# A change to a kernel

A Trainium2 kernel in raw Bass. Each change is traced through the code before it is run; then its result is given, and at the end why.

## The inputs

From the reference program:

~~~python
kernel_name = 'mk_lm_tower_d2_tok_ids256_r4_93718d'
~~~

The reference program's inputs, by name, type and shape:

~~~text
x: int32 [32, 512]
L0_tok_freq_bands: float32 [32]
L0_tok_w1: float32 [64, 128]
L0_tok_b1: float32 [128]
L0_tok_gamma: float32 [128]
L0_tok_beta: float32 [128]
L0_tok_w2: float32 [128, 64]
L0_tok_b2: float32 [64]
L0_attn_w_qkv: float32 [64, 192]
L0_attn_b_qkv: float32 [192]
L0_attn_w_proj: float32 [64, 64]
L0_attn_b_proj: float32 [64]
L0_ffn_router_w: float32 [8, 64]
L0_ffn_w1: float32 [8, 64, 64]
L0_ffn_b1: float32 [8, 64]
L0_ffn_w2: float32 [8, 64, 64]
L0_ffn_b2: float32 [8, 64]
L1_attn_Wqkv: float32 [64, 192]
L1_attn_bqkv: float32 [192]
L1_ffn_Wr: float32 [64, 8]
L1_ffn_br: float32 [8]
L1_ffn_W1: float32 [8, 64, 64]
L1_ffn_b1: float32 [8, 64]
L1_ffn_g1: float32 [8, 64]
L1_ffn_be1: float32 [8, 64]
L1_ffn_m1: float32 [8, 64]
L1_ffn_v1: float32 [8, 64]
L1_ffn_W2: float32 [8, 64, 64]
L1_ffn_b2: float32 [8, 64]
L1_ffn_g2: float32 [8, 64]
L1_ffn_be2: float32 [8, 64]
L1_ffn_m2: float32 [8, 64]
L1_ffn_v2: float32 [8, 64]
L1_ffn_Wo: float32 [8, 64, 64]
L1_ffn_bo: float32 [8, 64]
~~~

## The kernel

This version passes the check below. Parts that the changes do not touch are left out, as marked.

~~~python
from contextlib import ExitStack
import numpy as np
import concourse.bass as bass
from concourse import mybir
F32 = mybir.dt.float32
F32R = mybir.dt.float32r
BF16 = mybir.dt.bfloat16
I32 = mybir.dt.int32
ALU = mybir.AluOpType
ACT = mybir.ActivationFunctionType
AX = mybir.AxisListType.X
NB, T, D = 32, 512, 64
NP = NB // 2
HID = 2 * D
NF = D // 2
NE = 8
EP = NE // 2
NH, DH = 8, 8
KW, DIL = 31, 2
TG = T // DIL
QT = 32
NT = TG // QT
WIN = 64
# ... lines 24 to 27 left out
def window_start(t):
    return min(max(t * QT - KW // 2, 0), TG - WIN)
# ... lines 30 to 38 left out
def constants():
# ... lines 40 to 55 left out
    for half in range(2):
        for r in range(128):
            p = half * 128 + r
            first = min(max(p - KW // 2, 0), TG - KW) - window_start(p // QT)
# ... lines 60 to 69 left out
        for part in range(2):
# ... lines 71 to 76 left out
def allocate(nc, ctx):
    s = Buffers()
    def sb(name, shape, dt=F32):
        return ctx.enter_context(nc.sbuf_tensor(name, shape, dt))
    s.const = sb("const", [128, CONST_COLS])
# ... lines 82 to 91 left out
    s.a0_w = sb("a0_w", [128, 3, 128])
# ... lines 93 to 122 left out
def const(s, name, rows=128):
    at, n = CONST_AT[name]
    return s.const[0:rows, at:at + n]
def col(s, name, k=0):
    return s.cols[:, COLS[name] + k:COLS[name] + k + 1]
# ... lines 128 to 131 left out
def prepare(nc, s, a):
    with ExitStack() as ctx:
        def sb(name, shape, dt=F32):
            return ctx.enter_context(nc.sbuf_tensor(name, shape, dt))
        def sem(name):
            return ctx.enter_context(nc.semaphore(name))
# ... lines 138 to 158 left out
        ps = [ctx.enter_context(nc.psum_tensor(f"prep_ps{n}", [128, 512], F32)) for n in range(6)]
# ... lines 160 to 166 left out
        half = [lo, up]
# ... lines 168 to 215 left out
        def _(sp):
            sp.dma_start(x_in[:], a["x"]).then_inc(x_loaded, 16)
            sp.dma_start(s.const[:], a["const"]).then_inc(const_loaded, 16)
# ... lines 219 to 232 left out
        def _(te):
            te.wait_ge(const_loaded, 16)
            te.wait_ge(dve, 1)
            for c in range(4):
                nc.tensor.transpose(ps[0][:, c * NB:(c + 1) * NB], signal[:, c * 128:(c + 1) * 128],
                                    const(s, "ident", NB)[:, 0:NB]).then_inc(pe, 1)
# ... lines 239 to 244 left out
            nc.tensor.transpose(ps[2][:, 0:NB], sincos[:].rearrange("p a b -> p (a b)"),
                                const(s, "ident", NB)[:, 0:NB]).then_inc(pe, 1)
            nc.tensor.transpose(ps[3][0:NF, 0:NB], mag[:], const(s, "ident", NB)[:, 0:NB]).then_inc(pe, 1)
            te.wait_ge(dve, 21)
            nc.tensor.matmul(ps[4][:, 0:NB], w1m[:], mag_t[:], start=True, stop=True).then_inc(pe, 1)
            te.wait_ge(loaded, 16 * len(loads))
            nc.tensor.matmul(ps[5][:, 0:1], s.a0_wp[:], col(s, "a0_bv"), start=True, stop=True).then_inc(pe, 1)
        @block.vector
        def _(ve):
            n = [0]
            def step(ins):
                ins.then_inc(dve, 1)
# ... lines 257 to 298 left out
            wm = const(s, "winmask").rearrange("p (a w) -> p a w", a=2)
            for hf in range(2):
                step(v.tensor_copy(s.winmask[:, hf, :, :], wm[:, hf, :].unsqueeze(1).broadcast_to([128, NH, WIN])))
            step(v.tensor_copy(s.ident_b[:], const(s, "ident")))
            ve.wait_ge(pe, 12)
            step(v.tensor_tensor(col(s, "a0_bp"), ps[5][:, 0:1], col(s, "a0_bp"), ALU.add))
            def split(high, low, whole):
                step(v.tensor_copy(high, whole))
                step(v.tensor_tensor(low, whole, high.bitcast(F32), ALU.subtract))
# ... lines 308 to 313 left out
            step(v.tensor_scalar(bn[:, 0, :], cols4(s, "f1_v1"), BN_EPS, None, ALU.add))
            step(v.tensor_scalar(bn[:, 1, :], cols4(s, "f1_v2"), BN_EPS, None, ALU.add))
            step(v.tensor_scalar(v2row[:], v2row[:], BN_EPS, None, ALU.add))
# ... lines 317 to 320 left out
            for k in range(2):
                m = f"{k + 1}"
                step(v.tensor_tensor(cols4(s, "f1_g" + m), cols4(s, "f1_g" + m), bn[:, k, :], ALU.mult))
                step(v.tensor_tensor(bn[:, 2 + k, :], cols4(s, "f1_b" + m), cols4(s, "f1_m" + m), ALU.subtract))
                step(v.tensor_tensor(bn[:, 2 + k, :], bn[:, 2 + k, :], cols4(s, "f1_g" + m), ALU.mult))
                step(v.tensor_tensor(cols4(s, "f1_be" + m), cols4(s, "f1_be" + m), bn[:, 2 + k, :], ALU.add))
            step(v.tensor_tensor(g2row[:], g2row[:], v2row[:], ALU.mult))
            step(v.tensor_tensor(s.f1_w2[:].rearrange("p a b -> p (a b)"), s.f1_w2[:].rearrange("p a b -> p (a b)"), g2row[:], ALU.mult))
            for ep in range(EP):
                for c in range(2):
                    step(v.scalar_tensor_tensor(out=s.f1_wdup[:, ep, c, :], in0=s.f1_wo[:, ep, :], scalar=s.cols[:, COLS["f1_be2"] + ep:COLS["f1_be2"] + ep + 1],
                                                in1=bo[:, ep, :], op0=ALU.mult, op1=ALU.add))
            step(v.tensor_scalar(cols4(s, "f1_be2"), cols4(s, "f1_be2"), -1.0, None, ALU.mult))
# ... lines 334 to 337 left out
CREDITS = 16
def done(n):
    return n + (1 + CREDITS)
def give_credits(eng, *semaphores):
    for sem in semaphores:
        eng.sem_inc(sem, CREDITS)
def row(t, n):
    return t[:, bass.ds(n, 1), :].rearrange("p a b -> p (a b)")
class Step:
    def __init__(self, turn, offset, unroll):
        self.turn, self.offset, self.unroll = turn, offset, unroll
        self.n = turn * unroll + offset
        self.k = offset % unroll
    def of(self, size):
        return self.turn * (self.unroll // size) + self.offset // size
def staggered(eng, count, unroll, *stages):
    most = max(lead for lead, _ in stages)
    for n in range(-most, 0):
        for lead, stage in stages:
            if n + lead >= 0:
                stage(Step(0, n + lead, unroll))
    turns = count // unroll - 1
    with eng.Fori(0, turns) as turn:
        for k in range(unroll):
            for lead, stage in stages:
                stage(Step(turn, k + lead, unroll))
    for k in range(unroll):
        for lead, stage in stages:
            if k + lead < unroll:
                stage(Step(turns, k + lead, unroll))
def pool_copy(nc, s, out, in_):
    ones = s.one[:] if len(in_.shape) == 2 else s.one[:].unsqueeze(2)
    return nc.gpsimd.tensor_tensor(out, in_, ones.broadcast_to(in_.shape), ALU.mult)
def spectral_norm(nc, s):
    with ExitStack() as ctx:
        def sb(name, shape, dt=F32):
            return [ctx.enter_context(nc.sbuf_tensor(f"sn_{name}{k}", shape, dt)) for k in range(4)]
        def ps(name):
            return [ctx.enter_context(nc.psum_tensor(f"sn_{name}{k}", [128, T], F32)) for k in range(4)]
        def sem(name):
            return ctx.enter_context(nc.semaphore("sn_" + name))
        wh, wl = sb("wh", [128, HID], F32R), sb("wl", [128, HID], F32R)
        sq, ln, rstd = sb("sq", [128, T]), sb("ln", [128, T]), sb("rstd", [128, T])
        hid, var = ps("hid"), ps("var")
# ... lines 382 to 384 left out
        def _(pool):
            give_credits(pool, s_wh)
            def weights(at):
# ... lines 388 to 391 left out
                nc.gpsimd.tensor_tensor(wh[k][:], s.w1s[:], phase.broadcast_to([128, HID]), ALU.mult).then_inc(s_wh, 1)
            staggered(nc.gpsimd, NB, 4, (0, weights))
        @block.tensor
        def _(te):
            give_credits(te, s_hid, s_var)
# ... lines 397 to 402 left out
            def variance(at):
                n, k = at.n, at.k
                te.wait_ge(s_sq, done(n))
                te.wait_ge(s_ln, done(n - 4))
                nc.tensor.matmul(var[k][:], const(s, "mean128"), sq[k][:], start=True, stop=True).then_inc(s_var, 1)
            staggered(nc.tensor, NB, 4, (1, variance), (3, hidden))
        @block.scalar
        def _(sc):
            sc.preload_act_table_set("natural_log_exp_and_others")
            give_credits(sc, s_sq, s_ln, s_rstd)
            def squares(at):
                n, k = at.n, at.k
                sc.wait_ge(s_hid, done(n))
                sc.wait_ge(s_var, done(n - 4))
                nc.scalar.activation(sq[k][:], hid[k][:], ACT.Square, bias=s.tok_bias[:, bass.ds(n, 1)]).then_inc(s_sq, 1)
            def logarithm(at):
                n, k = at.n, at.k
                sc.wait_ge(s_var, done(n))
                sc.wait_ge(s_rstd, done(n - 4))
                nc.scalar.activation(ln[k][:], var[k][:], ACT.Ln, bias=s.eps[:]).then_inc(s_ln, 1)
            def root(at):
                n, k = at.n, at.k
                sc.wait_ge(s_ln, done(n))
                sc.wait_ge(s_z, done(n - 4))
                nc.scalar.activation(rstd[k][:], ln[k][:], ACT.Exp, scale=-0.5).then_inc(s_rstd, 1)
            staggered(nc.scalar, NB, 4, (2, squares), (1, logarithm), (0, root))
        @block.vector
        def _(ve):
            give_credits(ve, s_z, s_wl)
            def low(at):
                n, k = at.n, at.k
                ve.wait_ge(s_wh, done(n))
                ve.wait_ge(s_hid, done(n - 4))
                nc.vector.scalar_tensor_tensor(out=wl[k][:], in0=s.w1s[:], scalar=s.phase[:, bass.ds(n, 1)], in1=wh[k][:].bitcast(F32),
                                               op0=ALU.mult, op1=ALU.subtract).then_inc(s_wl, 1)
            def normalise(at):
                n, k = at.n, at.k
# ... lines 440 to 446 stand in the diff
        y = [ctx.enter_context(nc.psum_tensor(f"to_y{k}", [128, T], F32)) for k in range(4)]
        s_g, s_y, s_h = [ctx.enter_context(nc.semaphore("to_" + x)) for x in ("g", "y", "h")]
        block = ctx.enter_context(nc.Block())
        @block.scalar
        def _(sc):
            give_credits(sc, s_g)
            def gelu(at):
                sc.wait_ge(s_y, done(at.n - 4))
                nc.scalar.activation(g[at.k][:], s.z[:, bass.ds(at.n * 2, 2), :], ACT.Gelu, scale=col(s, "gamma"),
                                     bias=col(s, "beta")).then_inc(s_g, 1)
            staggered(nc.scalar, NP, 4, (0, gelu))
        @block.tensor
        def _(te):
            give_credits(te, s_y)
            def product(at):
                te.wait_ge(s_g, done(at.n))
                te.wait_ge(s_h, done(at.n - 4))
                nc.tensor.matmul(y[at.k][0:64, :], s.tok_w2[:], g[at.k][:, 0, :], start=True, stop=True)
                nc.tensor.matmul(y[at.k][64:128, :], s.tok_w2[:], g[at.k][:, 1, :], start=True, stop=True).then_inc(s_y, 1)
            staggered(nc.tensor, NP, 4, (0, product))
        @block.vector
        def _(ve):
            give_credits(ve, s_h)
            def bias(at):
                ve.wait_ge(s_y, done(at.n))
                nc.vector.tensor_scalar(row(s.h, at.n), y[at.k][:], col(s, "tok_b2"), None, ALU.add).then_inc(s_h, 1)
            staggered(nc.vector, NP, 4, (0, bias))
def layer_norm(nc, s, tag, features=False):
    with ExitStack() as ctx:
        def sb(name):
            return [ctx.enter_context(nc.sbuf_tensor(f"{tag}_{name}{k}", [128, T], F32)) for k in range(4)]
        sq, ln, rstd = sb("sq"), sb("ln"), sb("rstd")
        cen, var = [[ctx.enter_context(nc.psum_tensor(f"{tag}_{x}{k}", [128, T], F32)) for k in range(4)] for x in ("cen", "var")]
        s_cen, s_sq, s_var, s_ln, s_rstd, s_z, s_feat = [ctx.enter_context(nc.semaphore(f"{tag}_s_{x}"))
                                                         for x in ("cen", "sq", "var", "ln", "rstd", "z", "feat")]
        block = ctx.enter_context(nc.Block())
        @block.tensor
        def _(te):
            give_credits(te, s_cen, s_var)
            def centre(at):
                te.wait_ge(s_z, done(at.n - 4))
                nc.tensor.matmul(cen[at.k][:], const(s, "center"), row(s.h, at.n), start=True, stop=True).then_inc(s_cen, 1)
            def variance(at):
                te.wait_ge(s_sq, done(at.n))
                te.wait_ge(s_ln, done(at.n - 4))
                nc.tensor.matmul(var[at.k][:], const(s, "mean64"), sq[at.k][:], start=True, stop=True).then_inc(s_var, 1)
            staggered(nc.tensor, NP, 4, (1, variance), (3, centre))
        @block.scalar
        def _(sc):
            sc.preload_act_table_set("natural_log_exp_and_others")
            give_credits(sc, s_sq, s_ln, s_rstd)
# ... lines 498 to 501 left out
            def logarithm(at):
                sc.wait_ge(s_var, done(at.n))
                sc.wait_ge(s_rstd, done(at.n - 4))
                nc.scalar.activation(ln[at.k][:], var[at.k][:], ACT.Ln, bias=s.eps[:]).then_inc(s_ln, 1)
            def root(at):
                sc.wait_ge(s_ln, done(at.n))
                sc.wait_ge(s_z, done(at.n - 4))
                nc.scalar.activation(rstd[at.k][:], ln[at.k][:], ACT.Exp, scale=-0.5).then_inc(s_rstd, 1)
            staggered(nc.scalar, NP, 4, (2, squares), (1, logarithm), (0, root))
        @block.vector
        def _(ve):
            give_credits(ve, s_z)
            def normalise(at):
                ve.wait_ge(s_rstd, done(at.n))
                nc.vector.tensor_tensor(row(s.z, at.n), cen[at.k][:], rstd[at.k][:], ALU.mult).then_inc(s_z, 1)
            staggered(nc.vector, NP, 4, (0, normalise))
        @block.gpsimd
        def _(pool):
            if features:
                give_credits(pool, s_feat)
                def add(at):
                    pool.wait_ge(s_z, done(at.n))
                    pool.wait_ge(s_feat, done(at.n - 1))
                    nc.gpsimd.tensor_tensor(s.feat[:], s.feat[:], row(s.z, at.n), ALU.add).then_inc(s_feat, 1)
                staggered(nc.gpsimd, NP, 4, (0, add))
def neighbourhood_attention(nc, s):
    with ExitStack() as ctx:
        def sb(name, shape, dt=F32, n=2):
            return [ctx.enter_context(nc.sbuf_tensor(f"na_{name}{k}", shape, dt)) for k in range(n)]
        def ps(name, n=1):
            return [ctx.enter_context(nc.psum_tensor(f"na_{name}{k}", [128, 512], F32)) for k in range(n)]
        def sem(name):
            return ctx.enter_context(nc.semaphore("na_" + name))
        zt = sb("zt", [128, T])
        q = sb("q", [128, 2, 2, TG])
        kk = sb("k", [128, 2, TG])
        kblk = [s.z[:, NP + NH * k:NP + NH * k + NH, :].rearrange("p h (two t) -> p h two t", two=2) for k in range(2)]
        v = sb("v", [128, 2 * NT, 2, NH // 2, 18])
        diff, e = sb("diff", [128, NH * WIN]), sb("e", [128, NH * WIN])
        rowmax = sb("rowmax", [128, NH])
        et = sb("et", [128, NH // 2, 128])
# ... lines 543 to 557 stand in the diff
            for t in q:
                nc.gpsimd.memset(t[:], 0.0).then_inc(s_zero, 1)
            for t in v:
                nc.gpsimd.memset(t[:], 0.0).then_inc(s_zero, 1)
            pool.wait_ge(s_zero, 4)
            for t in v:
                nc.gpsimd.tensor_tensor(t[:, :, :, :, 16:18].rearrange("p a b c d -> p (a b c) d"),
                                        t[:, :, :, :, 16:18].rearrange("p a b c d -> p (a b c) d"),
                                        const(s, "vmask")[:, 16:18].unsqueeze(1).broadcast_to([128, 2 * NT * NH, 2]), ALU.add).then_inc(s_zero, 1)
            give_credits(pool, s_zt)
# ... lines 568 to 574 stand in the diff
        def _(te):
# ... lines 576 to 598 stand in the diff
                par, half, b = group(at)
                te.wait_ge(s_diff, done(at.n - 2))
                if at.k % 8 == 0:
                    te.wait_ge(s_k, done(at.of(8)))
                bank = p_s[at.k % 2]
                nc.tensor.matmul(bank[:, 0:NH * WIN], s.ident_b[:], s.winmask[:, half, :, :], start=True, stop=False, skip_group_check=True)
                for c in range(4):
                    t = 4 * half + c
                    w = window_start(t)
                    mm = nc.tensor.matmul(bank[QT * c:QT * c + QT, 0:NH * WIN], q[at.k // 8][:, b, par, t * QT:t * QT + QT],
                                          kblk[at.k // 8][:, :, par, w:w + WIN], start=False, stop=True, skip_group_check=True)
                mm.then_inc(s_score, 1)
            def transposes(at):
                te.wait_ge(s_e, done(at.n))
                te.wait_ge(s_etd, done(at.n - 2))
                for c in range(NH // 2):
                    mm = nc.tensor.transpose(p_t[at.k % 2][0:2 * WIN, c * 128:c * 128 + 128],
                                             e[at.k % 2][:, c * 2 * WIN:(c + 1) * 2 * WIN], const(s, "ident"))
                mm.then_inc(s_et, 1)
# ... lines 618 to 656 stand in the diff
                nc.scalar.activation(e[at.k % 2][:], diff[at.k % 2][:], ACT.Exp, scale=float(DH) ** -0.5).then_inc(s_e, 1)
            def fetch(at):
                sc.wait_ge(s_et, done(at.n))
                sc.wait_ge(s_o, done(at.n - 2))
                nc.scalar.activation(et[at.k % 2][0:2 * WIN, :, :].rearrange("p a b -> p (a b)"), p_t[at.k % 2][0:2 * WIN, :], ACT.Copy).then_inc(s_etd, 1)
            def fetch_output(at):
                if at.k % 2 == 1:
                    par, half, _ = group(at)
                    sc.wait_ge(s_ot, done(at.of(2)))
# ... lines 666 to 693 stand in the diff
                    if part == 5:
                        ins.then_inc(s_k, 1)
            def maximum(at):
                ve.wait_ge(s_score, done(at.n))
                sc_ = p_s[at.k % 2][:, 0:NH * WIN].rearrange("p (h w) -> p h w", h=NH)
                nc.vector.tensor_reduce(rowmax[at.k % 2][:], sc_, AX, ALU.max).then_inc(s_max, 1)
                ve.wait_ge(s_max, done(at.n))
                ve.wait_ge(s_e, done(at.n - 2))
                nc.vector.tensor_tensor(diff[at.k % 2][:].rearrange("p (h w) -> p h w", h=NH), sc_,
                                        rowmax[at.k % 2][:].unsqueeze(2).broadcast_to([128, NH, WIN]), ALU.subtract).then_inc(s_diff, 1)
# ... lines 704 to 710 stand in the diff
                nc.vector.tensor_tensor(on[at.k // 2 % 2][:, b, :].rearrange("p (c h d) -> p c h d", c=NH // 2, h=2),
                                        o[:, :, 0:16].rearrange("p c (h d) -> p c h d", h=2),
                                        rden[at.k % 2][:].unsqueeze(3).broadcast_to([128, NH // 2, 2, DH]), ALU.mult).then_inc(s_on, 1)
            def residual(at):
                if at.k % 8 == 7:
                    i = at.of(8)
                    ve.wait_ge(s_out, done(i))
# ... lines 718 to 724 stand in the diff
            return ctx.enter_context(nc.sbuf_tensor("ro_" + name, shape, dt))
        groups = NP * 4 * 2
        zt = [sb(f"zt{k}", [128, T]) for k in range(4)]
        logits, best, masked, picked, other = [sb(x, [128, groups, NE]) for x in ("logits", "best", "masked", "picked", "other")]
        first, second, top, total = [sb(x, [128, groups]) for x in ("first", "second", "top", "total")]
        p_l = [ctx.enter_context(nc.psum_tensor(f"ro_p{k}", [128, 4, 128], F32)) for k in range(4)]
        s_zt, s_l, s_ld, s_v, s_e = [ctx.enter_context(nc.semaphore("ro_" + x)) for x in ("s_zt", "s_l", "s_ld", "s_v", "s_e")]
        block = ctx.enter_context(nc.Block())
        def wide(t):
            return t[:].unsqueeze(2).broadcast_to([128, groups, NE])
        @block.gpsimd
        def _(pool):
            give_credits(pool, s_zt)
            def copy(at):
                pool.wait_ge(s_l, done(at.n - 4))
                pool_copy(nc, s, zt[at.k][:], row(s.z, at.n)).then_inc(s_zt, 1)
            staggered(nc.gpsimd, NP, 4, (0, copy))
        @block.tensor
        def _(te):
            give_credits(te, s_l)
            def product(at):
                te.wait_ge(s_zt, done(at.n))
                te.wait_ge(s_ld, done(at.n - 4))
                for c in range(4):
                    mm = nc.tensor.matmul(p_l[at.k][:, c, :], zt[at.k][:, c * 128:c * 128 + 128], s.moe_wr[:], start=True, stop=True)
                mm.then_inc(s_l, 1)
            staggered(nc.tensor, NP, 4, (0, product))
        @block.scalar
        def _(sc):
            sc.preload_act_table_set("natural_log_exp_and_others")
            sc.wait_ge(s_v, 11)
            nc.scalar.activation(masked[:], masked[:], ACT.Exp).then_inc(s_e, 1)
        @block.vector
        def _(ve):
            give_credits(ve, s_ld)
            all_logits = logits[:].rearrange("p (i g) e -> p i (g e)", i=NP)
            def fetch(at):
                ve.wait_ge(s_l, done(at.n))
                nc.vector.tensor_copy(row(all_logits, at.n).rearrange("p (c n) -> p c n", c=4), p_l[at.k][:, :, 0:2 * NE]).then_inc(s_ld, 1)
            staggered(nc.vector, NP, 4, (0, fetch))
            ve.wait_ge(s_ld, done(NP - 1))
            n = [0]
            def step(ins):
                ins.then_inc(s_v, 1)
# ... lines 769 to 771 left out
            rank = const(s, "rank").unsqueeze(1).broadcast_to([128, groups, NE])
            step(v.tensor_reduce(first[:], logits[:], AX, ALU.max))
            step(v.tensor_tensor(best[:], logits[:], wide(first), ALU.is_equal))
            step(v.tensor_tensor(best[:], best[:], rank, ALU.mult))
            step(v.tensor_reduce(top[:], best[:], AX, ALU.max))
            step(v.tensor_tensor(best[:], best[:], wide(top), ALU.is_equal))
            step(v.scalar_tensor_tensor(out=masked[:], in0=best[:], scalar=-3.0e38, in1=logits[:], op0=ALU.mult, op1=ALU.add))
            step(v.tensor_reduce(second[:], masked[:], AX, ALU.max))
            step(v.tensor_tensor(picked[:], masked[:], wide(second), ALU.is_equal))
            step(v.tensor_tensor(picked[:], picked[:], rank, ALU.mult))
            step(v.tensor_reduce(top[:], picked[:], AX, ALU.max))
            step(v.tensor_tensor(masked[:], logits[:], wide(first), ALU.subtract))
            step(v.tensor_tensor(picked[:], picked[:], wide(top), ALU.is_equal))
            step(v.tensor_tensor(picked[:], picked[:], best[:], ALU.add))
            ve.wait_ge(s_e, 1)
            step(v.tensor_tensor(other[:], picked[:], masked[:], ALU.mult))
            step(v.tensor_reduce(total[:], other[:], AX, ALU.add))
            step(v.reciprocal(total[:], total[:]))
            step(v.tensor_tensor(other[:], other[:], wide(total), ALU.mult))
# ... lines 791 to 793 left out
def stack_high(nc, s, zs, zrow):
    return pool_copy(nc, s, zs[:], zrow.unsqueeze(1).broadcast_to([128, 2, T]))
# ... lines 796 to 798 left out
def mixture_of_experts(nc, s):
    with ExitStack() as ctx:
        def sb(name, shape, dt=F32, n=2):
            return [ctx.enter_context(nc.sbuf_tensor(f"me_{name}{k}", shape, dt)) for k in range(n)]
        def ps(name, n=2):
            return [ctx.enter_context(nc.psum_tensor(f"me_{name}{k}", [128, T], F32)) for k in range(n)]
# ... lines 805 to 807 left out
        p_1, p_c, p_y, p_t = ps("p1"), ps("pc"), ps("py"), ps("pt", 1)[0]
        s_zero, s_ctin, s_high, s_low, s_hz, s_t, s_ct, s_w1, s_c, s_g, s_gw, s_w2, s_h = [
            ctx.enter_context(nc.semaphore("me_" + x)) for x in ("zero", "ctin", "high", "low", "hz", "t", "ct", "w1", "c", "g", "gw", "w2", "h")]
# ... lines 811 to 814 left out
        def _(pool):
            for t in ct:
                nc.gpsimd.memset(t[:].bitcast(F32), 0.0).then_inc(s_zero, 1)
            give_credits(pool, s_ctin, s_high, s_hz)
            def prepare(at):
                if at.k % 8 == 0:
                    i, k = at.of(8), at.k // 8
# ... lines 822 to 825 left out
                    nc.gpsimd.tensor_tensor(row(s.h, i), row(s.h, i), row(s.z, i), ALU.add).then_inc(s_hz, 1)
            staggered(nc.gpsimd, 8 * NP, 16, (0, prepare))
        @block.tensor
        def _(te):
            give_credits(te, s_t, s_w1, s_c, s_w2)
            te.wait_ge(s_zero, 2)
            def turn(at):
                if at.k % 8 == 0:
                    i = at.of(8)
                    te.wait_ge(s_ctin, done(i))
                    te.wait_ge(s_ct, done(i - 1))
                    for c in range(4):
                        mm = nc.tensor.transpose(p_t[0:4 * NE, c * 128:c * 128 + 128], ct_in[at.k // 8][:, c * 4 * NE:(c + 1) * 4 * NE], const(s, "ident"))
                    mm.then_inc(s_t, 1)
            def first(at):
                b, ep = where(at)
                if at.k % 8 == 0:
                    te.wait_ge(s_low, done(at.of(8)))
# ... lines 844 to 847 left out
            def spread(at):
                b, ep = where(at)
                if at.k % 8 == 0:
                    te.wait_ge(s_ct, done(at.of(8)))
                te.wait_ge(s_gw, done(at.n - 2))
                nc.tensor.matmul(p_c[at.k % 2][:], s.pick[:, b, ep, :], ct[at.k // 8][:], start=True, stop=True).then_inc(s_c, 1)
            def bias(at):
                if at.k % 8 == 0:
                    te.wait_ge(s_h, done(at.of(8) - 2))
# ... lines 857 to 864 left out
            staggered(nc.tensor, 8 * NP, 16, (4, first), (3, spread), (2, bias), (1, second), (10, turn))
        @block.scalar
        def _(sc):
            give_credits(sc, s_ct, s_g)
            def gelu(at):
# ... lines 870 to 872 left out
                nc.scalar.activation(g[at.k % 4][:], p_1[at.k % 2][:], ACT.Gelu, bias=col(s, "moe_b1", ep)).then_inc(s_g, 1)
            def fetch(at):
                if at.k % 8 == 0:
                    sc.wait_ge(s_t, done(at.of(8)))
                    sc.wait_ge(s_c, done(at.n - 9))
                    sc.wait_ge(s_w2, done(at.n - 9))
                    nc.scalar.activation(ct[at.k // 8][0:4 * NE, :], p_t[0:4 * NE, :], ACT.Copy).then_inc(s_ct, 1)
# ... lines 880 to 882 left out
        def _(ve):
            give_credits(ve, s_low, s_gw, s_h)
            def low(at):
# ... lines 886 to 890 left out
            def weigh(at):
# ... lines 892 to 894 left out
                nc.vector.tensor_tensor(gw[at.k % 4][:], p_c[at.k % 2][:], g[at.k % 4][:], ALU.mult).then_inc(s_gw, 1)
            def residual(at):
                if at.k % 8 == 7:
# ... lines 898 to 900 left out
                    nc.vector.tensor_tensor(row(s.h, i), p_y[at.k // 8][:], row(s.h, i), ALU.add).then_inc(s_h, 1)
            staggered(nc.vector, 8 * NP, 16, (2, weigh), (0, residual), (12, low))
def decayed_attention(nc, s):
    with ExitStack() as ctx:
        def sb(name, shape, dt=F32, n=4):
            return [ctx.enter_context(nc.sbuf_tensor(f"da_{name}{k}", shape, dt)) for k in range(n)]
        def ps(name, n=1):
            return [ctx.enter_context(nc.psum_tensor(f"da_{name}{k}", [128, T], F32)) for k in range(n)]
        zt = sb("zt", [128, T])
        zs = sb("zs", [128, 2, T], F32R)
        qh, ql, kk = sb("qh", [128, T], F32R), sb("ql", [128, T], F32R), sb("k", [128, T], F32R)
# ... lines 912 to 915 left out
        p_q, p_k, p_v, p_s, p_o = ps("pq")[0], ps("pk")[0], ps("pv")[0], ps("ps", 3), ps("po", 2)
        bank = [p_s[0][:, 0:width[0]], p_s[1][:, 0:width[1]], p_s[2][:, 0:width[2]], p_s[2][:, width[2]:width[2] + width[3]]]
        s_zt, s_high, s_low, s_qk, s_kh, s_kl, s_v, s_vt, s_s, s_sm, s_o, s_h, s_qh = [
            ctx.enter_context(nc.semaphore("da_" + x)) for x in ("s_zt", "high", "low", "qk", "kh", "kl", "v", "s_vt", "s", "sm", "o", "h", "s_qh")]
        block = ctx.enter_context(nc.Block())
        @block.gpsimd
        def _(pool):
            give_credits(pool, s_zt, s_high)
            def prepare(at):
                i = at.of(2)
                if at.k % 2 == 0:
                    pool.wait_ge(s_v, done(i - 4))
                    pool.wait_ge(s_qk, done(at.n - 7))
                    pool_copy(nc, s, zt[at.k // 2][:], row(s.z, i)).then_inc(s_zt, 1)
# ... lines 930 to 932 left out
        def _(te):
            give_credits(te, s_qk, s_v, s_s, s_o)
            def queries_keys(at):
# ... lines 936 to 938 left out
                for c, p in enumerate((p_q, p_k)):
                    nc.tensor.matmul(p[:], s.a1_qkh[:, c, :], z, start=True, stop=False)
                    mm = nc.tensor.matmul(p[:], s.a1_qkl[:, c, :], z, start=False, stop=True)
                mm.then_inc(s_qk, 1)
            def values(at):
                if at.k % 2 == 0:
# ... lines 945 to 947 left out
                    for c in range(4):
                        mm = nc.tensor.matmul(p_v[:, c * 128:c * 128 + 128], zt[at.k // 2][:, c * 128:c * 128 + 128], s.a1_wv[:], start=True, stop=True)
                    mm.then_inc(s_v, 1)
            def scores(at):
                te.wait_ge(s_kl, done(at.n))
                te.wait_ge(s_sm, done(4 * at.n - 1))
                for j in range(4):
                    keys = kk[at.k % 4][:, 128 * j:128 * j + 128]
                    nc.tensor.matmul(bank[j], keys, qh[at.k % 4][:, 128 * j:], start=True, stop=False, skip_group_check=True)
                    mm = nc.tensor.matmul(bank[j], keys, ql[at.k % 4][:, 128 * j:], start=False, stop=True, skip_group_check=True)
                    if j != 2:
                        mm.then_inc(s_s, 1)
            def outputs(at):
                b = at.k % 2
                te.wait_ge(s_sm, done(4 * at.n + 3))
                if b == 0:
                    te.wait_ge(s_vt, done(at.of(2)))
                    te.wait_ge(s_h, done(at.of(2) - 2))
                for j in range(4):
                    mm = nc.tensor.matmul(p_o[at.k // 2 % 2][64 * b:64 * b + 64, 128 * j:], vt[at.k // 2][:, j, 64 * b:64 * b + 64], sm[at.k % 2][j],
                                          start=(j == 0), stop=(j == 3), skip_group_check=True)
                mm.then_inc(s_o, 1)
            staggered(nc.tensor, NB, 8, (6, queries_keys), (6, values), (3, scores), (1, outputs))
        @block.scalar
        def _(sc):
            give_credits(sc, s_qh, s_kh)
            def high(at):
                sc.wait_ge(s_qk, done(at.n))
                sc.wait_ge(s_s, done(3 * at.n - 10))
                nc.scalar.activation(qh[at.k % 4][:], p_q[:], ACT.Identity, bias=col(s, "a1_bq")).then_inc(s_qh, 1)
                nc.scalar.activation(kk[at.k % 4][:], p_k[:], ACT.Identity, bias=col(s, "a1_bk")).then_inc(s_kh, 1)
            staggered(nc.scalar, NB, 8, (5, high))
        @block.vector
        def _(ve):
            give_credits(ve, s_low, s_kl, s_vt, s_sm, s_h)
            def low(at):
                ve.wait_ge(s_high, done(at.of(2)))
                stack_low(nc, zs[at.k // 2], row(s.z, at.of(2)), at.k % 2).then_inc(s_low, 1)
            def split(at):
# ... lines 987 to 991 left out
                nc.vector.scalar_tensor_tensor(out=kk[at.k % 4][up, :], in0=p_k[up, :], scalar=s.cols[up, COLS["a1_bk"]:COLS["a1_bk"] + 1],
                                               in1=kk[at.k % 4][up, :].bitcast(F32), op0=ALU.add, op1=ALU.subtract).then_inc(s_kl, 1)
            def values(at):
                if at.k % 2 == 0:
                    ve.wait_ge(s_v, done(at.of(2)))
                    ve.wait_ge(s_o, done(at.n - 7))
                    nc.vector.tensor_tensor(vt[at.k // 2], p_v[:].rearrange("p (c n) -> p c n", c=4),
                                            s.a1_bv[:].rearrange("p a b -> p (a b)").unsqueeze(1).broadcast_to([128, 4, 128]), ALU.add).then_inc(s_vt, 1)
            def decay(at):
                ve.wait_ge(s_o, done(at.n - 2))
                for j in range(4):
                    ve.wait_ge(s_s, done(3 * at.n + min(j, 2)))
                    nc.vector.tensor_tensor(sm[at.k % 2][j], bank[j], const(s, "decay")[:, 0:width[j]], ALU.mult).then_inc(s_sm, 1)
            def residual(at):
                if at.k % 2 == 1:
                    ve.wait_ge(s_o, done(at.n))
                    h = row(s.h, at.of(2))
                    nc.vector.tensor_tensor(h, p_o[at.k // 2 % 2][:], h, ALU.add).then_inc(s_h, 1)
            staggered(nc.vector, NB, 8, (7, low), (5, split), (5, values), (2, decay), (0, residual))
def soft_router(nc, s):
    with ExitStack() as ctx:
        def sb(name, shape):
            return ctx.enter_context(nc.sbuf_tensor("sr_" + name, shape, F32))
# ... lines 1015 to 1017 left out
        ps = [ctx.enter_context(nc.psum_tensor(f"sr_p{k}", [128, 4, 128], F32)) for k in range(6)]
        s_p, s_v, s_a = [ctx.enter_context(nc.semaphore("sr_" + x)) for x in ("pe", "dve", "act")]
        block = ctx.enter_context(nc.Block())
        @block.tensor
        def _(te):
            for c in range(4):
                nc.tensor.matmul(ps[0][:, c, :], s.feat[:, c * 128:c * 128 + 128], s.f1_wr[:], start=True, stop=True).then_inc(s_p, 1)
# ... lines 1025 to 1027 left out
                    nc.tensor.matmul(ps[1 + ep][:, c, :], wide_w[:, c, 2 * ep:2 * ep + 2, :].rearrange("p a b -> p (a b)"), const(s, "ident"),
                                     start=True, stop=True).then_inc(s_p, 1)
# ... lines 1030 to 1034 left out
        def _(sc):
# ... lines 1036 to 1038 left out
            for ep in range(EP):
                sc.wait_ge(s_p, 4 + 4 * (ep + 1))
                nc.scalar.activation(s.f1_w[:, ep, :], ps[1 + ep][:].rearrange("p a b -> p (a b)"), ACT.Copy).then_inc(s_a, 1)
            sc.wait_ge(s_p, 24)
            nc.scalar.activation(s.f1_r, ps[5][:].rearrange("p a b -> p (a b)"), ACT.Copy).then_inc(s_a, 1)
        @block.vector
        def _(ve):
            n = [0]
            def step(ins):
                ins.then_inc(s_v, 1)
# ... lines 1049 to 1063 left out
def soft_experts(nc, s, out):
    with ExitStack() as ctx:
        def sb(name, shape, dt=F32, n=2):
            return [ctx.enter_context(nc.sbuf_tensor(f"se_{name}{k}", shape, dt)) for k in range(n)]
        def ps(name, n=2):
            return [ctx.enter_context(nc.psum_tensor(f"se_{name}{k}", [128, T], F32)) for k in range(n)]
# ... lines 1070 to 1072 left out
        p_1, p_2, p_y, p_t = ps("p1"), ps("p2"), ps("py"), ps("pt", 1)[0]
        s_high, s_low, s_hr, s_w1, s_a1, s_w2, s_a2, s_wo, s_res, s_t, s_rows, *s_out = [
            ctx.enter_context(nc.semaphore("se_" + x)) for x in ("high", "low", "hr", "w1", "s_a1", "w2", "s_a2", "wo", "s_res", "t", "s_rows", "out0", "out1")]
# ... lines 1076 to 1079 left out
        def _(pool):
            give_credits(pool, s_high, s_hr)
            def prepare(at):
                if at.k % 8 == 0:
# ... lines 1084 to 1086 left out
                    nc.gpsimd.tensor_tensor(row(s.h, i), row(s.h, i), s.f1_r, ALU.add).then_inc(s_hr, 1)
            staggered(nc.gpsimd, 8 * NP, 16, (0, prepare))
        @block.tensor
        def _(te):
            give_credits(te, s_w1, s_w2, s_wo, s_t)
            def first(at):
                b, ep = where(at)
                if at.k % 8 == 0:
                    te.wait_ge(s_low, done(at.of(8)))
# ... lines 1096 to 1104 left out
            def third(at):
                b, ep = where(at)
                te.wait_ge(s_a2, done(at.n))
                if at.k % 8 == 0:
                    te.wait_ge(s_res, done(at.of(8) - 2))
                nc.tensor.matmul(p_y[at.k // 8][64 * b:64 * b + 64, :], s.f1_wo[:, ep, :], a2[at.k % 4][:], start=(ep == 0), stop=(ep == EP - 1),
                                 skip_group_check=True).then_inc(s_wo, 1)
            def turn(at):
                if at.k % 8 == 7:
# ... lines 1114 to 1116 left out
                    for c in range(4):
                        mm = nc.tensor.transpose(p_t[:, c * 128:c * 128 + 128], res[at.k // 8][:, c::4], const(s, "ident"))
                    mm.then_inc(s_t, 1)
            staggered(nc.tensor, 8 * NP, 16, (7, first), (5, second), (3, third), (1, turn))
        @block.scalar
        def _(sc):
            give_credits(sc, s_a1, s_rows)
            def relu(at):
# ... lines 1125 to 1127 left out
                nc.scalar.activation(a1[at.k % 4][:], p_1[at.k % 2][:], ACT.Relu, scale=col(s, "f1_g1", ep), bias=col(s, "f1_be1", ep)).then_inc(s_a1, 1)
            def fetch(at):
                if at.k % 8 == 7:
                    i = at.of(8)
                    sc.wait_ge(s_t, done(i))
                    sc.wait_ge(s_out[at.k // 8], at.of(16) * 16 + 16)
                    nc.scalar.activation(rows[at.k // 8][:].rearrange("p b t c -> p t b c"), p_t[:].rearrange("p (t b c) -> p t b c", t=4, b=2),
                                         ACT.Copy).then_inc(s_rows, 1)
            staggered(nc.scalar, 8 * NP, 16, (6, relu), (0, fetch))
        @block.vector
        def _(ve):
            give_credits(ve, s_low, s_a2, s_res)
            def low(at):
# ... lines 1141 to 1145 left out
            def weigh(at):
# ... lines 1147 to 1149 left out
                nc.vector.scalar_tensor_tensor(out=a2[at.k % 4][:], in0=p_2[at.k % 2][:], scalar=col(s, "f1_be2", ep), in1=s.f1_w[:, ep, :],
                                               op0=ALU.max, op1=ALU.mult).then_inc(s_a2, 1)
            def residual(at):
                if at.k % 8 == 7:
# ... lines 1154 to 1157 left out
                    nc.vector.tensor_tensor(res[at.k // 8][:], p_y[at.k // 8][:], row(s.h, i), ALU.add).then_inc(s_res, 1)
            staggered(nc.vector, 8 * NP, 16, (4, weigh), (2, residual), (12, low))
        @block.sync
        def _(sp):
            for x in s_out:
                sp.sem_inc(x, 16)
# ... lines 1164 to 1168 left out
            for x in s_out:
                sp.wait_ge(x, 16 * (1 + NP // 2))
# ... lines 1171 to 1204 left out
~~~

## The check

Each version is built for the chip and then run in the instruction-level simulator with its race detector on. The run must end, and the outputs must be finite and agree with the reference within bounds. A version can fail by a data race, a semaphore race, a deadlock, NaN or inf, wrong values, a read of memory that it has not written, or a refusal by the build. The simulator fills memory that was never written with NaN and refuses most reads of bytes that still belong to an earlier tile.

## Change 1, to the kernel above

~~~diff
--- before.py
+++ after.py
@@ -440,7 +440,7 @@
                 ve.wait_ge(s_rstd, done(n))
                 nc.vector.scalar_tensor_tensor(out=row(s.z, n), in0=hid[k][:], scalar=s.tok_bias[:, bass.ds(n, 1)],
                                                in1=rstd[k][:], op0=ALU.add, op1=ALU.mult).then_inc(s_z, 1)
-            staggered(nc.vector, NB, 4, (3, low), (0, normalise))
+            staggered(nc.vector, NB, 4, (4, low), (0, normalise))
 def tokenizer_output(nc, s):
     with ExitStack() as ctx:
         g = [ctx.enter_context(nc.sbuf_tensor(f"to_g{k}", [128, 2, T], F32)) for k in range(4)]
@@ -543,15 +543,16 @@
         rden = sb("rden", [128, NH // 2, 2])
         on = sb("on", [128, 2, D])
         ot = sb("ot", [128, 2, TG])
-        p_s, p_t, p_o, p_prep, p_ot, p_out = ps("ps", 2), ps("pt", 2), ps("po")[0], ps("pprep")[0], ps("pot")[0], ps("pout")[0]
+        p_s, p_t, p_o, p_prep, p_out = ps("ps", 2), ps("pt", 2), ps("po", 2), ps("pprep")[0], ps("pout")[0]
+        p_ot = p_out
         s_zt, s_prep, s_prepd, s_k, s_score, s_max, s_diff, s_e, s_et, s_etd, s_o, s_rden, s_on, s_ot, s_otd, s_out, s_h, s_zero = [
             sem(x) for x in ("zt", "prep", "prepd", "k", "score", "max", "diff", "e", "et", "etd", "o", "rden", "on", "ot", "otd", "out", "h", "zero")]
         block = ctx.enter_context(nc.Block())
-        PREP = 6
+        PREP = 4
         def group(at):
             g = at.k % 8
             return g // 4, g // 2 % 2, g % 2
-        def uses(i, part):
+        def product(i, part):
             return i * PREP + part
         @block.gpsimd
         def _(pool):
@@ -568,7 +569,7 @@
             def copy(at):
                 if at.k % 8 == 0:
                     i = at.of(8)
-                    pool.wait_ge(s_k, done(i - 2))
+                    pool.wait_ge(s_prep, done(product(i - 2, PREP - 1)))
                     pool_copy(nc, s, zt[at.k // 8][:], row(s.z, i)).then_inc(s_zt, 1)
             staggered(nc.gpsimd, 8 * NP, 16, (0, copy))
         @block.tensor
@@ -576,23 +577,22 @@
             give_credits(te, s_prep, s_score, s_et, s_o, s_ot, s_out)
             te.wait_ge(s_zero, 6)
             def prepare_pair(at):
-                part = at.k % 8
-                if part >= PREP:
+                if at.k % 2:
                     return
-                b = at.k // 8
+                part, b = at.k // 2 % PREP, at.k // 8
                 i = at.of(8)
                 if part == 0:
                     te.wait_ge(s_zt, done(i))
-                te.wait_ge(s_prepd, done(uses(i, part) - 1))
+                te.wait_ge(s_prepd, done(product(i, part) - 1))
+                bank = p_prep
                 if part < 2:
-                    mm = nc.tensor.matmul(p_prep[:], s.a0_w[:, part, :], zt[b][:], start=True, stop=True)
+                    mm = nc.tensor.matmul(bank[:], s.a0_w[:, 1 - part, :], zt[b][:], start=True, stop=True)
                 else:
                     for c in range(4):
-                        par, t = divmod(4 * (part - 2) + c, NT)
-                        first = par + DIL * window_start(t)
-                        window = zt[b][:, first:first + DIL * (WIN - 1) + 1:DIL]
-                        for head in range(2):
-                            mm = nc.tensor.matmul(p_prep[64 * head:64 * head + WIN, c * 128:c * 128 + 128], window, s.a0_w[:, 2, :],
+                        for half in range(2):
+                            first = part - 2 + DIL * window_start(4 * half + c)
+                            window = zt[b][:, first:first + DIL * (WIN - 1) + 1:DIL]
+                            mm = nc.tensor.matmul(bank[WIN * half:WIN * half + WIN, c * 128:c * 128 + 128], window, s.a0_w[:, 2, :],
                                                   start=True, stop=True, skip_group_check=True)
                 mm.then_inc(s_prep, 1)
             def scores(at):
@@ -618,39 +618,55 @@
             def values(at):
                 par, half, b = group(at)
                 te.wait_ge(s_etd, done(at.n))
-                te.wait_ge(s_on, done(at.n - 1))
+                te.wait_ge(s_on, done(at.n - 2))
                 for c in range(NH // 2):
                     for t in range(4):
-                        mm = nc.tensor.matmul(p_o[QT * t:QT * t + QT, c * 18:c * 18 + 18], et[at.k % 2][0:2 * WIN, c, QT * t:QT * t + QT],
+                        mm = nc.tensor.matmul(p_o[at.k % 2][QT * t:QT * t + QT, c * 18:c * 18 + 18], et[at.k % 2][0:2 * WIN, c, QT * t:QT * t + QT],
                                               v[at.k // 8][0:2 * WIN, par * NT + 4 * half + t, b, c, :], start=True, stop=True)
                 mm.then_inc(s_o, 1)
             def turn(at):
                 if at.k % 2 == 1:
                     te.wait_ge(s_on, done(at.n))
                     te.wait_ge(s_otd, done(at.of(2) - 1))
+                    if at.k % 8 == 1:
+                        te.wait_ge(s_h, done(at.of(8) - 1))
                     nc.tensor.transpose(p_ot[:, 0:128], on[at.k // 2 % 2][:].rearrange("p a b -> p (a b)"), const(s, "ident")).then_inc(s_ot, 1)
             def project(at):
                 if at.k % 8 == 7:
                     i = at.of(8)
                     te.wait_ge(s_otd, done(at.of(2)))
-                    te.wait_ge(s_h, done(i - 1))
                     nc.tensor.matmul(p_out[:], s.a0_wp[:], ot[at.k // 8][:].rearrange("p a b -> p (a b)"), start=True, stop=True).then_inc(s_out, 1)
-            staggered(nc.tensor, 8 * NP, 16, (9, scores), (6, transposes), (4, values), (2, turn), (0, project), (16, prepare_pair))
+            staggered(nc.tensor, 8 * NP, 16, (9, scores), (6, transposes), (4, values), (1, project), (2, turn), (16, prepare_pair))
         @block.scalar
         def _(sc):
             sc.preload_act_table_set("natural_log_exp_and_others")
-            give_credits(sc, s_e, s_etd, s_otd)
+            give_credits(sc, s_e, s_etd, s_otd, s_prepd)
             sc.wait_ge(s_zero, 6)
-            def queries(at):
-                if at.k % 8 == 0:
-                    i = at.of(8)
-                    sc.wait_ge(s_prep, done(uses(i, 0)))
-                    sc.wait_ge(s_score, done(at.n - 9))
+            def fetch_prepared(at):
+                if at.k % 2:
+                    return
+                part, i, k = at.k // 2 % PREP, at.of(8), at.k // 8
+                bank = p_prep
+                sc.wait_ge(s_prep, done(product(i, part)))
+                if part == 0:
+                    sc.wait_ge(s_k, done(i - 2))
+                    ins = nc.scalar.activation(kk[k][:], bank[:].rearrange("p (t two) -> p two t", two=2), ACT.Identity, bias=col(s, "a0_bk"))
+                elif part == 1:
+                    sc.wait_ge(s_score, done(i * 8 - 9))
                     for b in range(2):
                         half = slice(64 * b, 64 * b + 64)
-                        ins = nc.scalar.activation(q[at.k // 8][half, b, :, :], p_prep[half, :].rearrange("p (t two) -> p two t", two=2), ACT.Identity,
+                        ins = nc.scalar.activation(q[k][half, b, :, :], bank[half, :].rearrange("p (t two) -> p two t", two=2), ACT.Identity,
                                                    bias=s.cols[half, COLS["a0_bq"]:COLS["a0_bq"] + 1])
-                    ins.then_inc(s_prepd, 1)
+                else:
+                    if part == 2:
+                        sc.wait_ge(s_o, done(i * 8 - 9))
+                    for half in range(2):
+                        first = (part - 2) * NT + 4 * half
+                        for head in range(2):
+                            values = bank[WIN * half:WIN * half + WIN, :].rearrange("p (a d) -> p a d", d=2 * DH)[:, :, DH * head:DH * head + DH]
+                            out = v[k][WIN * head:WIN * head + WIN, first:first + 4, :, :, DH * head:DH * head + DH]
+                            ins = nc.scalar.activation(out.rearrange("p a b c d -> p (a b c) d"), values, ACT.Copy)
+                ins.then_inc(s_prepd, 1)
             def exponential(at):
                 sc.wait_ge(s_diff, done(at.n))
                 sc.wait_ge(s_et, done(at.n - 2))
@@ -666,28 +682,16 @@
                     if at.k % 8 == 1:
                         sc.wait_ge(s_out, done(at.of(8) - 2))
                     nc.scalar.activation(ot[at.k // 8][:, par, half * 128:half * 128 + 128], p_ot[:, 0:128], ACT.Copy).then_inc(s_otd, 1)
-            staggered(nc.scalar, 8 * NP, 16, (7, exponential), (5, fetch), (1, fetch_output), (15, queries))
+            staggered(nc.scalar, 8 * NP, 16, (7, exponential), (5, fetch), (1, fetch_output), (15, fetch_prepared))
         @block.vector
         def _(ve):
-            ve.sem_inc(s_prepd, CREDITS)
             give_credits(ve, s_max, s_diff, s_k, s_rden, s_on, s_h)
             ve.wait_ge(s_zero, 6)
-            def prepare_pair(at):
+            def keys_by_head(at):
                 part, i, b = at.k % 8, at.of(8), at.k // 8
-                if part == 1:
-                    ve.wait_ge(s_prep, done(uses(i, 1)))
-                    nc.vector.tensor_scalar(kk[b][:], p_prep[:].rearrange("p (t two) -> p two t", two=2), col(s, "a0_bk"), None, ALU.add)\
-                        .then_inc(s_prepd, 1)
-                elif 2 <= part < PREP:
-                    ve.wait_ge(s_prep, done(uses(i, part)))
-                    if part == 2:
-                        ve.wait_ge(s_o, done(i * 8 - 9))
-                    out = v[b][0:2 * WIN, 4 * (part - 2):4 * (part - 1), :, :, 0:16].rearrange("p a b c d -> p (a b c) d")
-                    nc.vector.tensor_tensor(out, p_prep[0:2 * WIN, :].rearrange("p (a d) -> p a d", d=16),
-                                            const(s, "vmask", 2 * WIN)[:, 0:16].unsqueeze(1).broadcast_to([2 * WIN, 32, 16]), ALU.mult).then_inc(s_prepd, 1)
                 if 2 <= part < 6:
                     if part == 2:
-                        ve.wait_ge(s_prepd, done(uses(i, 1)))
+                        ve.wait_ge(s_prepd, done(product(i, 0)))
                         ve.wait_ge(s_score, done(i * 8 - 9))
                     for h in (2 * part - 4, 2 * part - 3):
                         ins = nc.vector.tensor_scalar(kblk[b][:, h, :, :], kk[b][:], const(s, "headmask")[:, h:h + 1], None, ALU.mult)
@@ -704,7 +708,7 @@
             def normalise(at):
                 _, _, b = group(at)
                 ve.wait_ge(s_o, done(at.n))
-                o = p_o[:, 0:72].rearrange("p (c d) -> p c d", c=NH // 2)
+                o = p_o[at.k % 2][:, 0:72].rearrange("p (c d) -> p c d", c=NH // 2)
                 nc.vector.reciprocal(rden[at.k % 2][:], o[:, :, 16:18]).then_inc(s_rden, 1)
                 ve.wait_ge(s_rden, done(at.n))
                 ve.wait_ge(s_ot, done(at.of(2) - 2))
@@ -718,7 +722,7 @@
                     h = row(s.h, i).rearrange("p (t two) -> p two t", two=2)
                     nc.vector.scalar_tensor_tensor(out=h, in0=p_out[:].rearrange("p (two t) -> p two t", two=2), scalar=col(s, "a0_bp"),
                                                    in1=h, op0=ALU.add, op1=ALU.add).then_inc(s_h, 1)
-            staggered(nc.vector, 8 * NP, 16, (8, maximum), (3, normalise), (0, residual), (15, prepare_pair))
+            staggered(nc.vector, 8 * NP, 16, (8, maximum), (3, normalise), (1, residual), (15, keys_by_head))
 def route(nc, s):
     with ExitStack() as ctx:
         def sb(name, shape, dt=F32):
~~~

### Trace

1. Hunks in order.
- H1: `spectral_norm` vector lead of `low` 3 to 4; touches `wl`, `s_wh`, `s_hid`, `s_wl`, `s_z`.
- H2: `p_o` gets two banks, `p_ot = p_out`, `PREP` 6 to 4, `uses` renamed `product`.
- H3: pool `copy` waits on `s_prep` in place of `s_k`; touches `zt`.
- H4: TensorE `prepare_pair` on even steps only, keys first (`1 - part`), values by window half; `p_prep`, `s_prepd`.
- H5: `values` uses `p_o[at.k % 2]` and `s_on` n-2; the `s_h` wait moves from `project` to `turn`; `project` lead 1, placed before `turn`.
- H6: `fetch_prepared` on ScalarE writes `kk`, `q`, `v`; credits of `s_prepd` move there.
- H7: VectorE keeps only `keys_by_head` (`kblk`, `s_k`).
- H8: `normalise` reads `p_o[at.k % 2]`; `residual` lead 1.

2. Conventions. `done(n)` is n+17 on 16 credits, so it means n+1 increments; negative n passes at once. At loop step m a stage with lead L runs `at.n` = m+L, in list order. `staggered` warms up from `-most` and closes with `k + lead < unroll`, which covers all items when lead ≤ unroll. Lead 4 with unroll 4: warm-up items 0..3, loop 4..31, tail none. Complete.

3. H1: does `low(m+4)` before `normalise(m)` deadlock? `low(m+4)` waits `s_wh` item m+4 and `s_hid` item m. TensorE issues `hidden(m)` at its step m-3, after `variance(m-2)`. The waits of `hidden` and `weights` are left out. `hid[k]` is read by `normalise`; `hidden(m)` reuses the slot of item m-4, normalised at vector step m-4, earlier than step m. `wh` slot of m+4 is that of item m, read by `low(m)` at step m-4. `variance(m-2)` needs `s_sq` m-2, issued at scalar step m-4 after `root(m-5)`, which needs `s_z` m-9. All printed dependencies point to earlier vector steps. The reuse of `wl[k]` is closed by `ve.wait_ge(s_hid, done(n - 4))`.

4. H2: PSUM count: `p_s` 2, `p_t` 2, `p_o` 2, `p_prep` 1, `p_out` 1 gives 8 tensors of 512 fp32. The Trainium skill, PSUM — Partial Sum Buffer, gives 8 banks of 2 KiB per partition, so it fits exactly.

5. H3: can `zt[b]` be overwritten early? Its readers printed are the `prepare_pair` matmuls. `product(i-2, 3)` is the last for pair i-2: i=2 gives item 3, i=15 gives item 55. For i=0, `done(-5)` = 12 ≤ 16; i=1 gives 16. Closed.

6. H4 indices. `at.k // 2 % 4` for k=0,2,4,6 gives parts 0..3; k=8..14 gives the same with b=1. `s_prep` counts 4 per pair. Each part waits `s_prepd` `done(product - 1)`, so `p_prep` is free; ScalarE is now the only incrementer and reader. Parity is `part - 2`; tile 4·half+c. Largest window: `window_start(7)` = min(209,192) = 192, `first` = 385, end 385+127 = 512. In bounds. Output partitions 0..63 or 64..127, columns c·128, each matmul `start=True, stop=True`; the PSUM page says such a start clears bits and not data, so neighbours survive.

7. H6 layout. `bank` half gives [64, 32, 16], with a = c·8 + b·4 + pair; sliced to 8 columns of `head`. `out` is `v[k][64·head.., first:first+4, :, :, 8·head..]`, (a b c) = 4·2·4 = 32, uniform step 18. Tile index par·8 + 4·half + c matches the read `par * NT + 4 * half + t` in `values`. Off-diagonal columns stay at the pool's `memset` zeros, columns 16:18 keep `vmask`; `sc.wait_ge(s_zero, 6)` precedes. Input partitions 0..63 go to 64..127 and back; the Trainium skill does not say whether ScalarE may shift start partitions, so this stays a build risk. Both starts are multiples of 32. Keys: part 0 uses `a0_w[:, 1, :]` with `a0_bk`, part 1 `a0_w[:, 0, :]` with `a0_bq`, as the old parts 1 and 0 did.

8. Buffer reuse in H6/H7. `kk[k]`: `s_k` `done(i-2)` follows the last `kblk` write from it. `q[k]`: `s_score` item 8i-9 is the last of pair i-2. `v[k]`: `s_o` item 8i-9; part 3 follows part 2 on the same queue. `keys_by_head` waits `s_prepd` item 4i, the `kk` write.

9. Who orders `scores` after the `q` write? Besides `s_diff` 8i-2, `scores(8i)` waits `s_k` i, and `keys_by_head` now names only item 4i of `s_prepd`. TensorE order: `scores(8i)` at step 8i-9; `prepare_pair` part 2 (n=8i+4) at step 8i-12, waiting `done(product(i,2)-1)`, the `q` write. That wait lies earlier in the same stream, also in warm-up (i=0: steps -12 and -9). Closed.

10. `values(8i)` at step 8i-4 reads `v` parity 0 (part 2): part 3 at step 8i-10 waited on it. `values(8i+4)` at step 8i reads parity 1 (part 3): `prepare_pair(8i+8)` at step 8i-8 waits `product(i+1,0)-1` = part 3. For the last pair i=15 there is no `prepare_pair(128)`. Is part 3 of pair 15 ordered otherwise? ScalarE runs it (n=126) at step 111; `values(124)` waits `s_etd` 124, from `fetch` at scalar step 119, later on the same queue. The PSUM page calls the ScalarE queue strict FIFO. Between them, scalar waits do not name `s_prepd` 63, so the order rests on that increment completing after the earlier copy. A residual risk.

11. H5, shared bank `p_out`. Pair i: `turn` at n=8i+1,3,5,7 writes columns 0:128. `turn(8i+1)` at step 8i-1 waits `s_h` i-1 (residual finished reading) and `s_otd` of the previous. `project(8i+7)` at step 8i+6 waits `s_otd` 4i+3, the last fetch. In that same step `turn` has n=8i+8, even, idle; `turn(8i+9)` at step 8i+7 waits `s_h` i. `project` lost its `s_h` wait, but `turn(8i+1)` made it earlier. No overlap of engines on the bank.

12. Deadlock around it? `project(8i+7)` needs `fetch_output(8i+7)` at scalar step 8i+6, after `exponential(8i+13)` and `fetch(8i+11)`; `transposes(8i+11)` is TensorE step 8i+5, `diff` 8i+13 is vector step 8i+5, `scores(8i+13)` step 8i+4. Scalar step 8i+5 `fetch_prepared(8i+20)` needs `prepare_pair` at step 8i+4 and `s_o` 8i+7 (step 8i+3). `residual` at vector step 8i+6 follows `maximum(8i+14)`, `normalise(8i+9)` (values at step 8i+5, `s_ot` 4i+2). TensorE step 8i+7 before `turn`: `scores(8i+16)` needs `s_diff` 8i+14 and `s_k` i+2 (n=8i+21, vector step 8i+6, after `residual`, which needs `project` already issued). `keys_by_head` part 2 (vector step 8i+3) needs part 0 at scalar step 8i+1. `fetch_prepared` part 0 waits `s_k` i-2, long past. No cycle.

13. H8. `values(n)` rewrites `p_o[n%2]` after `s_on` n-2; `normalise(n)` reads after `s_o` n; neighbours use the other bank. All 72 columns and 128 partitions are written.

14. Weighing. No certain fault appears. Open risks: the last pair's `v` order (step 10), the partition shift (step 7), unseen waits in H1. The riskiest new access is `turn` writing `p_out`, closed by `te.wait_ge(s_h, done(at.of(8) - 1))`. A pass is forecast.

Verdict before the run: it passes the check (chance of passing: 66 in 100).

### Result

The version passed the check.

## Why change 1 passed

A near version failed with a data race:

~~~text
PsumBankConflict: PSUM bank conflict (core 0): DVE READ(na_po0) and the earlier PE WRITE(na_po0) both use PSUM bank 7, partitions 0-31, and nothing orders them: the earlier instruction is PE instruction #268 and engine DVE is only synchronized with PE instructions through #250.
Prior Instruction I-1466 :  PE Matmult wait:S[na_on]>=16 out=[dt.float32@na_po0_set+128:[[512, 32], [1, 18]]] in=[dt.float32@na_v0_set+72:[[2304, 128], [1, 18]], dt.float32@na_et1_set:[[512, 128], [1, 32]]] start_tensor_calc=True stop_tensor_calc=True tile_size=(128, 32) tile_position=(0, 0) 
[cut]
~~~

From that version to this one (the hunks that bear on the fault; 4 others are left out):

~~~diff
--- before.py
+++ after.py
@@ -544,7 +544,6 @@
         on = sb("on", [128, 2, D])
         ot = sb("ot", [128, 2, TG])
-        p_s, p_t, p_prep, p_out, (po_bank,) = ps("ps", 2), ps("pt", 2), ps("pprep", 2), ps("pout")[0], ps("po")
-        p_o = [po_bank[:, 128 * k:128 * k + 72] for k in range(2)]
-        p_ot = po_bank[:, 256:384]
+        p_s, p_t, p_o, p_prep, p_out = ps("ps", 2), ps("pt", 2), ps("po", 2), ps("pprep")[0], ps("pout")[0]
+        p_ot = p_out
         s_zt, s_prep, s_prepd, s_k, s_score, s_max, s_diff, s_e, s_et, s_etd, s_o, s_rden, s_on, s_ot, s_otd, s_out, s_h, s_zero = [
             sem(x) for x in ("zt", "prep", "prepd", "k", "score", "max", "diff", "e", "et", "etd", "o", "rden", "on", "ot", "otd", "out", "h", "zero")]
@@ -630,12 +629,13 @@
                     te.wait_ge(s_on, done(at.n))
                     te.wait_ge(s_otd, done(at.of(2) - 1))
-                    nc.tensor.transpose(p_ot, on[at.k // 2 % 2][:].rearrange("p a b -> p (a b)"), const(s, "ident")).then_inc(s_ot, 1)
+                    if at.k % 8 == 1:
+                        te.wait_ge(s_h, done(at.of(8) - 1))
+                    nc.tensor.transpose(p_ot[:, 0:128], on[at.k // 2 % 2][:].rearrange("p a b -> p (a b)"), const(s, "ident")).then_inc(s_ot, 1)
             def project(at):
                 if at.k % 8 == 7:
                     i = at.of(8)
                     te.wait_ge(s_otd, done(at.of(2)))
-                    te.wait_ge(s_h, done(i - 1))
                     nc.tensor.matmul(p_out[:], s.a0_wp[:], ot[at.k // 8][:].rearrange("p a b -> p (a b)"), start=True, stop=True).then_inc(s_out, 1)
-            staggered(nc.tensor, 8 * NP, 16, (9, scores), (6, transposes), (4, values), (2, turn), (0, project), (16, prepare_pair))
+            staggered(nc.tensor, 8 * NP, 16, (9, scores), (6, transposes), (4, values), (1, project), (2, turn), (16, prepare_pair))
         @block.scalar
         def _(sc):
@@ -709,5 +709,5 @@
                 _, _, b = group(at)
                 ve.wait_ge(s_o, done(at.n))
-                o = p_o[at.k % 2].rearrange("p (c d) -> p c d", c=NH // 2)
+                o = p_o[at.k % 2][:, 0:72].rearrange("p (c d) -> p c d", c=NH // 2)
                 nc.vector.reciprocal(rden[at.k % 2][:], o[:, :, 16:18]).then_inc(s_rden, 1)
                 ve.wait_ge(s_rden, done(at.n))
~~~

The weakest place is `p_o`, now that `values` waits only `te.wait_ge(s_on, done(at.n - 2))`. TensorE may write item n while VectorE still reads item n-1. The kernel before the change had one `p_o` and waited on `at.n - 1`.

The deciding rule comes from the Trainium skill, PSUM — Partial Sum Buffer: two engines in one bank and quadrant collide even on disjoint columns. The message applies the same rule.

`ps("po", 2)` keeps it right. Each tensor is `[128, 512]` fp32, a whole 2 KiB bank, so neighbouring items sit in different banks, and the wait orders n after n-2.

The near version cut both buffers from one bank: `po_bank[:, 128 * k:128 * k + 72]`. I-1466 is `values` for n=1: `done(-1)` is 16, the output is `na_po0_set+128`, and the input is `na_et1_set`. The credits meet that wait at once.

The read is likely `normalise` for n=0. After the last matmul of `values` 0 come 8 prepare matmuls, 5 score matmuls and 4 transposes, so the next write is the 18th, which matches #250 to #268.

The eighth bank is found by `p_ot = p_out` and a single `p_prep`. That sharing is guarded by `te.wait_ge(s_h, done(at.of(8) - 1))` in `turn`; its removal is not run.

The trace in hindsight. Step 13 decided it with "neighbours use the other bank", supported by the count of 8 banks in step 4. Step 14 ranked `turn` writing `p_out` as riskiest; the near version failed on `p_o`, which step 13 closed in a line.

Step 3 rested on the left-out waits of `hidden` and `weights`. Step 7 took the row order of `a0_w` from the old parts.

The pass settles three doubts for the build and simulator: the ScalarE copy across partition halves (step 7), the last pair's `v` ordered by the ScalarE queue alone (step 10), and the lead of 4 (step 3). The chip is not run.

To carry over. When a PSUM buffer is doubled and the writer's wait is relaxed from n-1 to n-2, check that the two copies lie in different banks; column slices of one bank still collide between TensorE and VectorE on the same quadrant.
